# A change to a kernel

A Trainium2 kernel in raw Bass. Each change is traced through the code before it is run; then its result is given, and at the end why.

## The inputs

The reference program's inputs, by name, type and shape:

~~~text
x: float32 [16, 256, 256]
ctx_1024: float32 [16, 120, 256]
L0_attn_W_KQV: float32 [768, 256]
L0_attn_W_O: float32 [256, 256]
L0_xattn_Wq: float32 [256, 256]
L0_xattn_bq: float32 [256]
L0_xattn_Wk: float32 [256, 256]
L0_xattn_bk: float32 [256]
L0_xattn_Wv: float32 [256, 256]
L0_xattn_bv: float32 [256]
L0_xattn_Wo: float32 [256, 256]
L0_xattn_bo: float32 [256]
L0_ffn_Wq: float32 [256, 512]
L0_ffn_bq: float32 [512]
L0_ffn_K1: float32 [64, 32]
L0_ffn_K2: float32 [64, 32]
L0_ffn_W_up: float32 [16384, 256]
L0_ffn_W_down: float32 [16384, 256]
L1_attn_ocr_context: float32 [4, 512, 256]
L1_attn_Wq: float32 [256, 256]
L1_attn_bq: float32 [256]
L1_attn_Wk: float32 [256, 256]
L1_attn_bk: float32 [256]
L1_attn_Wv: float32 [256, 256]
L1_attn_bv: float32 [256]
L1_attn_Wo: float32 [256, 256]
L1_attn_bo: float32 [256]
L1_attn_ocr_bias: float32 [256]
L1_xattn_w_cq: float32 [256]
L1_xattn_b_cq: float32 []
L1_xattn_w_c: float32 [256]
L1_xattn_b_c: float32 []
L1_xattn_w_q: float32 [256]
L1_xattn_b_q: float32 []
L1_xattn_W_l: float32 [256, 1024]
L1_xattn_b_l: float32 [256]
L1_ffn_W1: float32 [8, 256, 1024]
L1_ffn_b1: float32 [8, 1024]
L1_ffn_W2: float32 [8, 1024, 256]
L1_ffn_b2: float32 [8, 256]
L1_ffn_Wr: float32 [256, 8]
L1_ffn_br: float32 [8]
~~~

## The kernel

This version passes the check below. Parts that the changes do not touch are left out, as marked.

~~~python
from contextlib import ExitStack
import concourse.bass as bass
import numpy as np
from concourse import mybir
P = 128
ALU = mybir.AluOpType
ACT = mybir.ActivationFunctionType
AX = mybir.AxisListType
F32 = mybir.dt.float32
BF16 = mybir.dt.bfloat16
U32 = mybir.dt.uint32
I32 = mybir.dt.int32
F16 = mybir.dt.float16
B, S, D = 16, 256, 256
CTX = 120
HEADS, HD = 16, 16
# ... lines 17 to 19 left out
TILES = B * TT
DC = D // P
EPS = 1e-5
def wait(eng, sem, value):
    if isinstance(value, int) and value <= 0:
        return
    eng.wait_ge(sem, value)
class Steps:
    def __init__(self, eng, sem):
        self.eng, self.sem, self.n = eng, sem, 0
    def link(self, instruction):
        self.n += 1
        instruction.then_inc(self.sem, 1)
        self.eng.wait_ge(self.sem, self.n)
# ... lines 34 to 37 left out
class Room:
# ... lines 39 to 45 left out
    def sb(self, name, shape, dt=F32):
        return self.ctx.enter_context(self.nc.sbuf_tensor(f"{self.stage}_{name}", shape, dt))
    def ps(self, name, shape, dt=F32):
        return self.ctx.enter_context(self.nc.psum_tensor(f"{self.stage}_{name}", shape, dt))
    def sem(self, name):
        self.sems.append(self.nc.alloc_semaphore(f"{self.stage}_{name}"))
        return self.sems[-1]
# ... lines 53 to 65 left out
def norm_stage(nc, name, x_all, mean, rstd):
    with ExitStack() as ctx:
# ... lines 68 to 83 left out
        def _(dve):
# ... lines 85 to 97 left out
            steps.link(nc.vector.tensor_tensor(t0[:], guess[:], guess[:], ALU.mult))
            steps.link(nc.vector.tensor_tensor(root[:], t0[:], var[:], ALU.mult))
            steps.link(nc.vector.tensor_scalar(t0[:], root[:], -0.5, 1.5, ALU.mult, ALU.add))
            steps.link(nc.vector.tensor_tensor(rstd[:], guess[:], t0[:], ALU.mult))
def attention_stage(nc, kind, x_all, mean, rstd, ident, d):
    rope = kind == "causal"
    cross = kind == "cross"
    KN = CTX if cross else P
    KT = 1 if cross else TT
# ... lines 107 to 119 stand in the diff
    qcol = {q: sum(seen[i] for i in range(q)) for q in range(TT)}
    COLS = sum(S - qfrom[k] for k in range(KT))
    REACH = 2
    near = {k: (max(0, k * P - REACH), min(S, (k + 1) * P + REACH)) for k in range(KT)}
# ... lines 124 to 131 stand in the diff
        nload = len(w) + 2
        if rope:
            tab = {n: sb(n, [P, S]) for n in ("cosq", "sinq", "cosk", "sink")}
# ... lines 135 to 141 stand in the diff
            bk = sb("bk", [P, DC])
            bv = sb("bv", [P, D])
            bo = sb("bo", [P, D])
            nload += 4
        if kind == "band":
            bias2 = sb("bias2", [P, DC])
            band = sb("band", [P, TT, S])
            nload += 2
        if cross:
            nload += 1
            ctx_sb = sb("ctx", [P, B, D])
            ctx_one = sb("ctx_one", [P, D])
# ... lines 154 to 162 stand in the diff
        nmax = sb("nmax", [P, TT, HEADS])
        nrest = sb("nrest", [CH, S])
        npart = sb("npart", [CH, 2, 3, S], BF16)
        probT = sb("probT", [P, 8, COLS])
        oq = sb("oq", [P, NQUAD, S])
# ... lines 168 to 171 left out
        qscratch = nc.dram_tensor(f"{kind}_qscratch", (2, DC, 6, P, S), BF16).ap()
        kscratch = nc.dram_tensor(f"{kind}_kscratch", (2, DC, 3, P, KS), BF16).ap()
        nscratch = nc.dram_tensor(f"{kind}_nscratch", (2, 2, 3, CH, S), BF16).ap()
        ps_p = ps("ps_p", [P, 2, 512])
# ... lines 176 to 178 left out
        ps_n = ps("ps_n", [P, 512])
        weights = sem("weights")
        ready = sem("ready")
        xn_ready = sem("xn_ready")
        xt_done = sem("xt_done")
# ... lines 184 to 189 stand in the diff
        stacked = [sem(f"stacked{c}") for c in range(DC)]
        v_done = sem("v_done")
        v_used = sem("v_used")
        s1_done = sem("s1_done")
        nmax_ready = sem("nmax_ready")
# ... lines 195 to 205 left out
        spread_done = sem("spread_done")
        on_ready = sem("on_ready")
        y_done = sem("y_done")
        y_used = sem("y_used")
        step = sem("step")
# ... lines 211 to 217 stand in the diff
                if s > 0:
                    e.factor(b, par, s - 1)
                if s == 0:
                    if there(b - 1):
                        e.turn_max(b, par, 1)
# ... lines 223 to 233 left out
                if there(b + 2):
# ... lines 235 to 238 left out
                    if s in PROJECT:
                        e.project(b + 2, par, PROJECT.index(s))
                if s == OUT and there(b - 1):
                    e.out(b - 1)
                if there(b + 1):
                    if s == VALUES:
                        e.values(b + 1, 1 - par)
                    e.find(b + 1, 1 - par, s)
                    if s == CH + 1:
                        e.turn_max(b + 1, 1 - par, 0)
                if s == STACK and there(b + 2):
                    e.stack(b + 2, par, 0)
            e.factor(b, par, HEADS - 1)
            e.end()
        def program(eng, e):
            e.norm(0)
            e.turn(0, 0)
            for j in range(NJ):
# ... lines 257 to 262 left out
            for j in range(NJ):
                e.project(1, 1, j)
            e.stack(1, 1, 0)
            for h in range(HEADS):
                e.find(0, 0, h)
                if h % CH == CH - 1:
                    e.turn_max(0, 0, h // CH)
# ... lines 270 to 296 left out
        def _(sp):
# ... lines 298 to 303 left out
            if rope:
                for n in tab:
                    sp.dma_start(tab[n][:], d[f"{n}"]).then_inc(weights, 16)
# ... lines 307 to 316 left out
                sp.dma_start(band[:], chunks(d["band"])).then_inc(weights, 16)
            def settle(sem, value):
                wait(sp, sem, value)
                sp.wait_ge(weights, 16 * nload)
            class Sync(Part):
# ... lines 322 to 327 stand in the diff
                                         part[:, j, a:a + 1, :].broadcast_to((P, slots, S))).then_inc(parts_out, 16)
                    else:
                        sp.dma_start(kscratch[par, c].rearrange("s p t -> p s t"), part[:, j, :, 0:KS]).then_inc(parts_out, 16)
                def stack(self, b, par, c):
                    settle(parts_out, OUTS * (b + 1))
# ... lines 333 to 338 stand in the diff
                                     by_head(kscratch[par, c, a:a + slots])).then_inc(stacked[c], 16)
                def turn_max(self, b, par, c):
                    settle(n_ready, 2 * b + c + 1)
                    sp.dma_start(nscratch[par, c].rearrange("a h t -> h a t"), npart[:, c, :, :]).then_inc(n_out, 16)
                    settle(n_out, 16 * (2 * b + c + 1))
                    sp.dma_start(qs[ROWS:ROWS + 3, par, c * CH:(c + 1) * CH, :], nscratch[par, c]).then_inc(n_in[c], 16)
            program(sp, Sync())
        @block.tensor
        def _(pe):
            pe.wait_ge(weights, 16 * nload)
            pe.wait_ge(ready, 1)
            def values_before(b):
                return b - 1 if not isinstance(b, int) else min(b, max(1, b - 1))
            class Tensor(Part):
                def turn(self, b, par):
                    pe.wait_ge(xn_ready, b + 1)
                    wait(pe, proj_used, NJ * b)
                    pe.wait_ge(y_used, max(1, b - 2) if isinstance(b, int) else b - 2)
                    for t in range(TT):
                        for c in range(DC):
                            mm = nc.tensor.transpose(ps_p[:, 0, c * S + t * P:c * S + (t + 1) * P],
                                                     xn[:, t, c * P:(c + 1) * P], ident[:])
                    mm.then_inc(xt_done, 1)
                    if cross:
                        wait(pe, v_used, values_before(b))
                        for c in range(DC):
                            mm = nc.tensor.transpose(ps_p[:, 1, c * CTX:(c + 1) * CTX], ctx_one[0:CTX, c * P:(c + 1) * P],
                                                     ident[0:CTX, 0:CTX])
                        mm.then_inc(xt_done, 1)
                def project(self, b, par, j):
                    if j == 0:
                        pe.wait_ge(xt_used, (2 if cross else 1) * (b + 1))
                        wait(pe, v_used, values_before(b))
                    if j >= 2:
# ... lines 373 to 383 stand in the diff
                    if isinstance(b, int) and b in (0, B - 1):
                        pe.wait_ge(proj_used, NJ * (b + 1) - (1 if b == 0 else 0))
                    else:
                        pe.wait_ge(proj_used, NJ * (b + 2) - 1)
                    wait(pe, v_used, b)
                    src = ctxT if cross else xnT
                    for k in range(KT):
                        for c in range(DC):
                            mm = nc.tensor.matmul(ps_p[0:KN, 1, k * D:(k + 1) * D], src[:, par, c, k * KN:(k + 1) * KN],
                                                  w["wv"][:, c, :], start=(c == 0), stop=(c == DC - 1))
                    mm.then_inc(v_done, 1)
                def find(self, b, par, h):
                    if h % CH == 0:
                        pe.wait_ge(stacked[h // CH], STACKED * (b + 1))
                    wait(pe, nmax_ready, HEADS * b + h - 1)
                    for q in range(TT):
                        c0, n = qcol[q], seen[q]
                        mm = nc.tensor.matmul(ps_1[:, h % 2, c0:c0 + n], qs[0:ROWS, par, h, q * P:(q + 1) * P],
                                              ks[0:ROWS, par, h, 0:n], start=True, stop=not rope)
                        if rope:
                            mm = nc.tensor.matmul(ps_1[:, h % 2, c0 + q * P:c0 + (q + 1) * P], ident16[:], mask[:, 0, :],
                                                  start=False, stop=True)
                    mm.then_inc(s1_done, 1)
                def turn_max(self, b, par, c):
                    pe.wait_ge(nmax_ready, HEADS * b + CH * (c + 1))
                    wait(pe, n_ready, 2 * b + c)
                    wait(pe, on_ready, 2 * (b - 1))
                    for t in range(TT):
                        mm = nc.tensor.transpose(ps_n[0:CH, t * P:(t + 1) * P], nmax[:, t, c * CH:(c + 1) * CH], ident[:])
                    mm.then_inc(nt_done, 1)
                def head(self, b, par, h):
                    if h % CH == 0:
                        pe.wait_ge(n_in[h // CH], 16 * (b + 1))
                    wait(pe, p_ready, HEADS * b + h - 1)
                    for k in range(KT):
                        c0, n = kcol[k], S - qfrom[k]
                        mm = nc.tensor.matmul(ps_2[0:KN, h % 2, c0:c0 + n], ks[0:ROWS + 3, par, h, k * KN:(k + 1) * KN],
                                              qs[0:ROWS + 3, par, h, qfrom[k]:S], start=True, stop=not rope)
                        if rope:
# ... lines 423 to 425 left out
                def weigh(self, b, par, j):
                    if j == 0:
                        pe.wait_ge(v_used, b + 1)
                    pe.wait_ge(b_ready if kind == "band" else p_ready, HEADS * b + 4 * j + 4)
# ... lines 430 to 446 left out
                def normalise(self, b):
                    pe.wait_ge(rr_ready, b + 1)
                    for half, bank in enumerate((ps_n, ps_o)):
                        for n in range(2):
                            mm = nc.tensor.matmul(bank[:, n * S:(n + 1) * S], spread[:, 2 * half + n, :], rr[:],
                                                  start=True, stop=True)
                        mm.then_inc(spread_done, 1)
                def out(self, b):
                    pe.wait_ge(on_ready, 2 * (b + 1))
                    pe.wait_ge(proj_used, min(NJ * (b + 4), NJ * B) if isinstance(b, int) else NJ * (b + 4))
                    pe.wait_ge(y_used, b + 1)
                    for t in range(TT):
                        for j in range(NQUAD):
                            mm = nc.tensor.matmul(ps_p[:, 0, t * D:(t + 1) * D], onT[:, j, t * P:(t + 1) * P],
# ... lines 461 to 464 left out
        def _(act):
# ... lines 466 to 468 left out
            class Scalar(Part):
                def turn(self, b, par):
                    act.wait_ge(xt_done, (2 if cross else 1) * b + 1)
                    nc.scalar.activation(xnT[:, par].rearrange("p c s -> p (c s)"), ps_p[:, 0, :], ACT.Copy).then_inc(xt_used, 1)
                    if cross:
                        act.wait_ge(xt_done, 2 * b + 2)
                        nc.scalar.activation(ctxT[:, par].rearrange("p c s -> p (c s)"), ps_p[:, 1, 0:DC * CTX],
# ... lines 476 to 481 stand in the diff
                    wait(act, parts_out, OUTS * b)
                    qk, c = JOBS[j]
                    n = S if qk == 0 else KS
                    for dst in (full[:, j % 2, 0:n], part[:, j, 0, 0:n]):
                        ins = nc.scalar.activation(dst, ps_p[:, (j + 1) % 2, 0:n], ACT.Identity,
                                                   bias=(bq, bk)[qk][:, c:c + 1], scale=(0.25, 1.0)[qk])
                    ins.then_inc(proj_used, 1)
                def values(self, b, par):
                    if not rope:
# ... lines 491 to 493 left out
                    for k in range(KT):
                        ins = nc.scalar.activation(va[:, par, k, :, 0:HD],
                                                   ps_p[:, 1, k * D:(k + 1) * D].rearrange("p (h e) -> p h e", h=HEADS),
                                                   ACT.Copy)
                    ins.then_inc(v_used, 1)
                def head(self, b, par, h):
                    act.wait_ge(s2_done, HEADS * b + h + 1)
                    wait(act, pv_done, NQUAD * b + h // 4 - 1)
                    nc.scalar.activation(probT[0:KN, h % 8, :], ps_2[0:KN, h % 2, 0:COLS], ACT.Exp).then_inc(p_ready, 1)
                def weigh(self, b, par, j):
                    act.wait_ge(pv_done, NQUAD * b + j + 1)
                    if j == 0:
                        wait(act, on_ready, 2 * b)
                    nc.scalar.activation(oq[:, j, :], ps_o[:, 0:S], ACT.Copy).then_inc(oq_ready, 1)
            program(act, Scalar())
        @block.gpsimd
        def _(pool):
# ... lines 511 to 519 stand in the diff
                    pool.wait_ge(rest_ready, NJ * b + j + 1)
                    nc.gpsimd.tensor_tensor(part[:, j, 2, 0:n], rest[:, 0:n], part[:, j, 1, 0:n],
                                            ALU.subtract).then_inc(split_ready, 1)
            program(pool, Pool())
        @block.vector
        def _(dve):
            dve.wait_ge(weights, 16 * nload)
            steps = Steps(dve, step)
            if rope:
                steps.link(nc.vector.tensor_copy(ident16[:], ident[:]))
                steps.link(nc.vector.tensor_copy(mask[:], maskf[:]))
            else:
                if kind == "band":
                    steps.link(nc.vector.tensor_tensor(bq[:], bq[:], bias2[:], ALU.add))
                steps.link(nc.vector.tensor_scalar(bq[:], bq[:], 0.25, None, ALU.mult))
            nc.vector.memset(ks[ROWS:ROWS + 3, :, :, :], 1.0).then_inc(y_used, 1)
# ... lines 536 to 538 left out
            class Vector(Part):
                def norm(self, b):
                    wait(dve, xt_done, (2 if cross else 1) * b)
                    for t in range(TT):
                        ins = nc.vector.tensor_scalar(xn[:, t, :], x_all[:, b * TT + t, :], mean[:, b * TT + t, :],
                                                      rstd[:, b * TT + t, :], ALU.subtract, ALU.mult)
                    if cross:
                        ins = nc.vector.tensor_copy(ctx_one[0:CTX, :], ctx_sb[0:CTX, b, :])
                    ins.then_inc(xn_ready, 1)
                def project(self, b, par, j):
                    if not rope:
# ... lines 550 to 565 stand in the diff
                    dve.wait_ge(v_done, b + 1)
                    wait(dve, pv_done, NQUAD * (b - 1))
                    for k in range(KT):
                        ins = nc.vector.tensor_tensor(
                            va[0:KN, par, k, :, 0:HD],
                            ps_p[0:KN, 1, k * D:(k + 1) * D].rearrange("p (h e) -> p h e", h=HEADS),
                            bv[0:KN, :].rearrange("p (h e) -> p h e", h=HEADS), ALU.add)
                    ins.then_inc(v_used, 1)
                def find(self, b, par, h):
                    dve.wait_ge(s1_done, HEADS * b + h + 1)
                    if rope:
# ... lines 577 to 579 left out
                    else:
                        ins = nc.vector.tensor_reduce(nmax[:, :, h],
                                                      ps_1[:, h % 2, 0:TT * KS].rearrange("p (q k) -> p q k", q=TT),
                                                      AX.X, ALU.max, negate=True)
                    ins.then_inc(nmax_ready, 1)
                def turn_max(self, b, par, c):
# ... lines 586 to 589 left out
                    steps.link(nc.vector.tensor_copy(high, ps_n[0:CH, 0:S]))
                    nc.vector.tensor_tensor(nrest[:], ps_n[0:CH, 0:S], high, ALU.subtract)
                    steps.link(nc.vector.tensor_tensor(middle, ps_n[0:CH, 0:S], high, ALU.subtract))
                    nc.vector.tensor_tensor(low, nrest[:], middle, ALU.subtract).then_inc(n_ready, 1)
                def factor(self, b, par, h):
                    if kind != "band":
                        return
                    dve.wait_ge(p_ready, HEADS * b + h + 1)
                    for k in range(KT):
                        lo, hi = near[k]
                        e = probT[:, h % 8, kcol[k] + lo:kcol[k] + hi]
                        ins = nc.vector.tensor_tensor(e, e, band[:, k, lo:hi], ALU.mult)
# ... lines 602 to 605 left out
                def normalise(self, b):
                    wait(dve, y_done, b)
                    for half, bank in enumerate((ps_n, ps_o)):
                        dve.wait_ge(spread_done, 2 * b + half + 1)
                        nc.vector.tensor_tensor(onT[:, 2 * half:2 * half + 2, :], oq[:, 2 * half:2 * half + 2, :],
                                                bank[:].rearrange("p (j s) -> p j s", j=2), ALU.mult).then_inc(on_ready, 1)
                def out(self, b):
                    dve.wait_ge(y_done, b + 1)
                    wait(dve, y_used, b + 1)
                    for t in range(TT):
                        src = ps_p[:, 0, t * D:(t + 1) * D]
                        if not rope:
                            steps.link(nc.vector.tensor_tensor(ytmp[:, t, :], src, bo[:], ALU.add))
                            src = ytmp[:, t, :]
                        xt = x_all[:, b * TT + t, :]
                        ins = nc.vector.tensor_tensor(xt, src, xt, ALU.add)
# ... lines 622 to 625 left out
NQ = 8
HALF = 32
# ... lines 628 to 642 left out
def peer_stage(nc, x_all, mean, rstd, ident, d):
    with ExitStack() as ctx:
        r = Room(nc, ctx, "peer")
        sb, ps, sem = r.sb, r.ps, r.sem
        SEL = NQ * TOP
        wq = sb("wq", [P, DC, 2 * NQ * HALF])
# ... lines 649 to 678 left out
        rest = sb("rest", [P, 2, P])
# ... lines 680 to 723 left out
        def _(sp):
            sp.dma_start(wq[:], d["peer_wq"].rearrange("(c p) n -> p c n", p=P)).then_inc(loaded, 16)
            for dst, name in ((bq, "peer_bq"), (keys, "peer_keys"), (iota, "iota")):
                sp.dma_start(dst[:], d[name]).then_inc(loaded, 16)
# ... lines 728 to 744 left out
        def _(pe):
# ... lines 746 to 792 left out
            def turn_uvw(t):
                pe.wait_ge(uvw_ready, t + 1)
                pe.wait_ge(q_used, min(t + 2, TILES) if isinstance(t, int) else t + 2)
# ... lines 796 to 830 left out
            def rest():
# ... lines 832 to 834 left out
        def _(act):
            act.wait_ge(loaded, 16 * NLOAD)
            def take_x(t, par):
                act.wait_ge(xt_done, t + 1)
                nc.scalar.activation(xnT[:, par, :, :].rearrange("p c s -> p (c s)"), ps_q[:, 0:DC * P],
                                     ACT.Copy).then_inc(xt_used, 1)
# ... lines 841 to 845 left out
            def take_s(t):
                act.wait_ge(s_done, t + 1)
                wait(act, halves_done, t)
                nc.scalar.activation(s[:].rearrange("p g k -> p (g k)"), ps_s[:].rearrange("p a k -> p (a k)"),
                                     ACT.Copy).then_inc(s_used, 1)
# ... lines 851 to 857 left out
            def take_code(t):
                act.wait_ge(cand_ready, t + 1)
                nc.scalar.activation(code[:].rearrange("p h n j -> p (h n) j"),
                                     cand[:, 1].rearrange("p h n -> p (h n)").unsqueeze(2).broadcast_to((P, NQ * NPAD, 2)),
                                     ACT.Copy).then_inc(code_ready, 1)
            def take_uvw(t, par):
# ... lines 864 to 868 left out
                nc.scalar.activation(wT[0:SEL, :], ps_q[0:SEL, 2 * P:3 * P], ACT.Copy).then_inc(uvw_used, 1)
# ... lines 870 to 933 left out
        def _(dve):
# ... lines 935 to 940 left out
            def norm(t):
                wait(dve, xt_done, t)
                nc.vector.tensor_scalar(xn[:], x_all[:, t, :], mean[:, t, :], rstd[:, t, :], ALU.subtract,
                                        ALU.mult).then_inc(xn_ready, 1)
# ... lines 945 to 956 left out
            def weigh(t, par, n):
# ... lines 958 to 961 left out
                nc.vector.tensor_tensor(gs, ps_w[:, n % 2, :].rearrange("p (k v) -> p v k", v=EV), gs,
                                        ALU.mult).then_inc(gw_ready, 1)
# ... lines 964 to 988 left out
            def candidates(t):
                dve.wait_ge(halves_done, t + 1)
                dst, one, two = (x.rearrange("p k h n -> p (k h) n") for x in (cand[:], ranks[:, 0], ranks[:, 1]))
                rows = 2 * NQ
# ... lines 993 to 1021 left out
            def places(t):
# ... lines 1023 to 1027 left out
                nc.vector.tensor_tensor(ew[:], tv[:, :, 0:TOP], tv[:, :, 0:1].broadcast_to((P, NQ, TOP)),
                                        ALU.subtract).then_inc(exp_in, 1)
            def lookup(t):
# ... lines 1031 to 1034 left out
                rows = eq[:].rearrange("p h k n j -> p (h k) (n j)")
# ... lines 1036 to 1099 left out
            def rest():
# ... lines 1101 to 1103 left out
def bidaf_stage(nc, x_all, mean, rstd, ident, d):
    with ExitStack() as ctx:
# ... lines 1106 to 1271 left out
        def _(act):
# ... lines 1273 to 1275 left out
            def take(z, n, b):
# ... lines 1277 to 1279 left out
                nc.scalar.activation(z.qT[:].rearrange("p c s -> p (c s)"), z.p1[:, 0:DC * CTX], ACT.Copy).then_inc(z.t_used, 1)
# ... lines 1281 to 1290 left out
            def take_prob(z, n, b):
                act.wait_ge(z.pt_done, n + 1)
                nc.scalar.activation(z.probT[0:CTX, :], z.p3[0:CTX, 0:S], ACT.Copy).then_inc(z.pt_used, 1)
            def take_a(z, n, b):
                act.wait_ge(z.a_done, n + 1)
                nc.scalar.activation(z.aT[:].rearrange("p c s -> p (c s)"), z.p0[:], ACT.Copy).then_inc(z.a_used, 1)
            each(act, [take, exps, eexp, take_prob, take_a])
        @block.vector
        def _(dve):
# ... lines 1300 to 1334 left out
            def batch_row(z, n, b):
                dve.wait_ge(z.eexp_ready, n + 1)
                steps.link(nc.vector.reciprocal(z.ei[:], z.es[:]))
                nc.vector.tensor_scalar(z.arow[:], z.erow[:], z.ei[:], None, ALU.mult).then_inc(z.arow_ready, 1)
# ... lines 1339 to 1348 left out
            def product(z, n, b):
                dve.wait_ge(z.a_used, n + 1)
                nc.vector.tensor_tensor(z.caT[:], z.aT[:], z.cT[:], ALU.mult).then_inc(z.ca_ready, 1)
# ... lines 1352 to 1364 left out
TOPE = 2
# ... lines 1366 to 1373 left out
def moe_stage(nc, x_all, mean, rstd, ident, d):
    with ExitStack() as ctx:
        r = Room(nc, ctx, "moe")
        sb, ps, sem = r.sb, r.ps, r.sem
# ... lines 1378 to 1400 left out
        slot = sb("slot", [P, TILES, TOPE], I32)
# ... lines 1402 to 1409 left out
        at = 0
# ... lines 1411 to 1420 left out
        at = 0
        full = view(at, TILES, E)
# ... lines 1423 to 1487 left out
        w1_in = [[sem(f"w1_in{p}{half}") for half in range(2)] for p in range(2)]
# ... lines 1489 to 1512 left out
        def tile_step(e, i, par, forward=(True, True), back=True):
# ... lines 1514 to 1549 left out
        def _(sp):
# ... lines 1551 to 1564 left out
            class Sync(Part):
# ... lines 1566 to 1573 left out
                def stream(self, i, par):
                    ex = sp.value_load(expert[0:1, bass.ds(2 * i + par, 1)], min_val=0, max_val=E - 1)
                    for half in range(2):
                        if not isinstance(i, int) or i > 0:
                            after(h_done, 2 * (2 * i + par - 2) + half + 1)
                        sp.dma_start(w1[:, par, half].unsqueeze(1),
                                     w1_rows[:, bass.ds(ex, 1), :, half * HB * P:(half + 1) * HB * P]).then_inc(w1_in[par][half], 16)
# ... lines 1581 to 1608 left out
        def _(pe):
            pe.wait_ge(loaded, 16 * NLOAD)
            pe.wait_ge(const_ready, 1)
            class Tensor(Part):
# ... lines 1613 to 1641 left out
                def hidden(self, i, par):
                    pe.wait_ge(xgt_used, 2 * i + par + 1)
                    for half in range(2):
                        pe.wait_ge(w1_in[par][half], 16 * (i + 1))
                        wait(pe, bias_ready, 2 * (2 * i + par) + half - 1)
# ... lines 1647 to 1685 left out
        def _(act):
            act.wait_ge(loaded, 16 * NLOAD)
            nc.scalar.activation(es[:, 0, :], ident[:, 0:1], ACT.Exp)
            class Scalar(Part):
# ... lines 1690 to 1695 left out
                def route(self, g):
# ... lines 1697 to 1700 left out
                    nc.scalar.activation(rwT[:], ps_x[0:E, :], ACT.Copy).then_inc(rwt_used, 1)
                def turn(self, i, par):
                    act.wait_ge(xgt_done, 2 * i + par + 1)
                    wait(act, h_done, 2 * (2 * i + par - 1))
                    nc.scalar.activation(xgT[:, par].rearrange("p c q -> p (c q)"), ps_x[:, 0:D], ACT.Copy).then_inc(xgt_used, 1)
                def hidden(self, i, par):
                    for half in range(2):
                        act.wait_ge(bias_ready, 2 * (2 * i + par) + half + 1)
# ... lines 1709 to 1715 left out
        def _(pool):
# ... lines 1717 to 1725 left out
            for q in range(PAIRS):
                wait(pool, sum_ready, q - 1)
                for u in range(2):
                    for k in range(TOPE):
                        nc.gpsimd.indirect_dma_start(pair[:, q % 2, u, k, :], None, y_dram,
                                                     bass.IndirectOffsetOnAxis(slot[:, 2 * q + u, k:k + 1], 0)).then_inc(paired[q % 2], 16)
        @block.vector
        def _(dve):
# ... lines 1734 to 1738 left out
            class Vector(Part):
# ... lines 1740 to 1746 left out
                def route(self, g):
# ... lines 1748 to 1754 left out
                    nc.vector.tensor_tensor(ew[:], top[:, :, 0:TOPE], top[:, :, 0:1].broadcast_to((P, GT, TOPE)),
                                            ALU.subtract).then_inc(exp_in, 1)
# ... lines 1757 to 1780 left out
                def hidden(self, i, par):
                    ex = dve.value_load(expert[0:1, bass.ds(2 * i + par, 1)], min_val=0, max_val=E - 1)
                    wait(dve, y_done, 2 * i + par - 1)
                    for half in range(2):
                        dve.wait_ge(h_done, 2 * (2 * i + par) + half + 1)
                        chunks = slice(half * HB, (half + 1) * HB)
                        nc.vector.tensor_tensor(hT[:, par, chunks, :], ps_h[:, half, :].rearrange("p (m q) -> p m q", m=HB),
                                                b1[:, ex, chunks].unsqueeze(2).broadcast_to((P, HB, P)),
# ... lines 1789 to 1797 left out
            nc.vector.tensor_scalar(steps128, iota[:, 0:MAXT], float(P), None, ALU.mult)
            nc.vector.tensor_tensor(below, iota[:, 0:E].unsqueeze(2).broadcast_to((P, E, E)),
                                    iota[:, 0:E].unsqueeze(1).broadcast_to((P, E, E)), ALU.is_gt)
            steps.link(nc.vector.tensor_copy(total, ps_h[:, 1, 0:E]))
            steps.link(nc.vector.tensor_tensor(above, total.unsqueeze(2).broadcast_to((P, E, MAXT)),
                                               steps128.unsqueeze(1).broadcast_to((P, E, MAXT)), ALU.is_gt))
            steps.link(nc.vector.tensor_reduce(ntile, above, AX.X, ALU.add))
            steps.link(nc.vector.tensor_tensor(prior, ntile.unsqueeze(1).broadcast_to((P, E, E)), below, ALU.mult))
            steps.link(nc.vector.tensor_reduce(first, prior, AX.X, ALU.add))
            steps.link(nc.vector.tensor_scalar(start, first, float(P), None, ALU.mult))
            steps.link(nc.vector.tensor_tensor(full, ps_h[:, 0, 0:TILES * E].rearrange("p (t e) -> p t e", e=E),
                                               start.unsqueeze(1).broadcast_to((P, TILES, E)), ALU.add))
            steps.link(nc.vector.tensor_tensor(picked, hot[:], full.unsqueeze(2).broadcast_to((P, TILES, TOPE, E)), ALU.mult))
            steps.link(nc.vector.tensor_reduce(slotf, picked, AX.X, ALU.add))
            steps.link(nc.vector.tensor_copy(slot[:], slotf))
            nc.vector.tensor_scalar(slot_int[:, 0], slot[:], P.bit_length() - 1, None, ALU.logical_shift_right)
            steps.link(nc.vector.tensor_scalar(slot_int[:, 1], slot[:], P - 1, None, ALU.bitwise_and))
            nc.vector.tensor_copy(tilef, slot_int[:, 0])
            steps.link(nc.vector.tensor_copy(rowf, slot_int[:, 1]))
            def place(t):
                for k in range(TOPE):
                    wait(dve, hot_used, TOPE * t + k - 1)
                    nc.vector.tensor_scalar(rowhot[:, k, :], iota[:], rowf[:, t, k:k + 1], None, ALU.is_equal)
                    nc.vector.tensor_scalar(tilehot[:, k, 0, :], iota[:, 0:JT], tilef[:, t, k:k + 1], iota[:, bass.ds(t, 1)],
                                            ALU.is_equal, ALU.mult)
                    nc.vector.tensor_scalar(tilehot[:, k, 1, :], iota[:, 0:JT], tilef[:, t, k:k + 1], pid[:],
                                            ALU.is_equal, ALU.mult).then_inc(hot_ready, 1)
# ... lines 1825 to 1827 left out
            steps.link(nc.vector.tensor_tensor(passed[0:1], iota[0:1, 0:JT].unsqueeze(2).broadcast_to((1, JT, E)),
                                               first[0:1].unsqueeze(1).broadcast_to((1, JT, E)), ALU.is_ge))
# ... lines 1830 to 1833 left out
            steps.link(nc.vector.scalar_tensor_tensor(tokf, ps_y[:, 0, 0:JT], float(P), tokf, ALU.mult, ALU.add))
# ... lines 1835 to 1838 left out
            def add(i, par):
                dve.wait_ge(xr_in[par], 16 * (i + 1))
                dve.wait_ge(paired[par], 16 * 2 * TOPE * (i + 1))
                for k in range(TOPE):
                    for u in range(2):
                        t = 4 * i + 2 * par + u
                        ins = nc.vector.scalar_tensor_tensor(xr[:, par, u, :], pair[:, par, u, k, :], weight[:, t, k:k + 1],
                                                             xr[:, par, u, :], ALU.mult, ALU.add)
# ... lines 1847 to 1853 left out
def _rows_first(np, wt):
    v = wt.reshape(wt.shape[:-1] + (DC, HEADS // DC, HD))
    return np.swapaxes(v, -1, -2).reshape(wt.shape)
def _slot_rows(np, wt):
    out = np.zeros((HEADS, SLOT, wt.shape[1]), wt.dtype)
    out[:, :HD] = wt.reshape(HEADS, HD, wt.shape[1])
# ... lines 1860 to 1877 stand in the diff
    row, col = np.arange(P)[:, None], np.arange(P)[None, :]
    c["pack"] = (row == col[:, :SLOT] % 4 * SLOT + HD).astype(f)
    c["spread"] = np.stack([row == SLOT * j + col // SLOT for j in range(4)], 1).astype(f)
    c["pid"] = np.arange(P, dtype=f)[:, None]
    c["tri"] = (row < col).astype(f)
    i = np.arange(S)
    near = np.abs(i[:, None] - i[None, :]) <= 2
    c["band"] = np.where(near, f(np.exp(0.1)), f(1.0)).astype(f)
    return c
def _lay_out(np, v):
    a = _constants(np)
# ... lines 1889 to 1896 stand in the diff
              f"{kind}_wv": v[f"{name}_Wv"].T, f"{kind}_wo": _slot_rows(np, v[f"{name}_Wo"].T),
              f"{kind}_bq": _chunk_bias(np, v[f"{name}_bq"]), f"{kind}_bk": _chunk_bias(np, v[f"{name}_bk"]),
              f"{kind}_bv": v[f"{name}_bv"], f"{kind}_bo": v[f"{name}_bo"]}
    a["band_bias"] = _chunk_bias(np, v["L1_attn_ocr_bias"])
    k1, k2 = v["L0_ffn_K1"].T, v["L0_ffn_K2"].T
    keys = np.zeros((4, HALF, 4, KEYS), k1.dtype)
    for n in range(4):
        keys[n, :, n, :] = (k1, k2)[n % 2]
    a |= {"peer_wq": v["L0_ffn_Wq"], "peer_bq": v["L0_ffn_bq"].reshape(4, P).T, "peer_keys": keys.reshape(P, 4 * KEYS),
          "peer_down": v["L0_ffn_W_down"][:EXPERTS].reshape(P, EV, D).transpose(2, 1, 0),
          "peer_up": v["L0_ffn_W_up"][:EXPERTS].reshape(P, EV, D)}
    wl = v["L1_xattn_W_l"].T
    a |= {"bidaf_wl": wl, "bidaf_bl": v["L1_xattn_b_l"],
          "bidaf_vec": np.stack([v["L1_xattn_w_cq"], v["L1_xattn_w_c"], v["L1_xattn_w_q"]]).reshape(3, DC, P).transpose(2, 0, 1),
          "bidaf_b": np.stack([v["L1_xattn_b_cq"], v["L1_xattn_b_c"], v["L1_xattn_b_q"]]).reshape(1, 3)}
    a |= {"moe_w1": v["L1_ffn_W1"], "moe_w2": v["L1_ffn_W2"], "moe_b2": v["L1_ffn_b2"], "moe_wr": v["L1_ffn_Wr"],
          "moe_br": v["L1_ffn_br"], "moe_b1": v["L1_ffn_b1"].reshape(E, HC, P).transpose(2, 0, 1)}
    return {k: np.ascontiguousarray(x) for k, x in a.items()}
def decoder(nc, d):
    with ExitStack() as ctx:
        def sb(name, shape):
            return ctx.enter_context(nc.sbuf_tensor(name, shape, F32))
# ... lines 1919 to 1935 left out
def kernel(**inputs):
    import numpy as np
    import concourse.bacc as bacc
    from concourse.bass_utils import run_bass_kernel_spmd
    arrays = {f"in_{k}": v for k, v in _lay_out(np, {k: np.asarray(v) for k, v in inputs.items()}).items()}
    nc = bacc.Bacc("TRN2", target_bir_lowering=False, num_devices=1)
    d = {k[3:]: nc.dram_tensor(k, v.shape, mybir.dt.from_np(v.dtype), kind="ExternalInput").ap() for k, v in arrays.items()}
# ... lines 1943 to 1945 left out
~~~

## The check

Each version is built for the chip and then run in the instruction-level simulator with its race detector on. The run must end, and the outputs must be finite and agree with the reference within bounds. A version can fail by a data race, a semaphore race, a deadlock, NaN or inf, wrong values, a read of memory that it has not written, or a refusal by the build. The simulator fills memory that was never written with NaN and refuses most reads of bytes that still belong to an earlier tile.

## Change 1, to the kernel above

~~~diff
--- before.py
+++ after.py
@@ -107,13 +107,15 @@
     KS = KT * KN
     NQUAD = HEADS // 4
     CH = HEADS // DC
-    JOBS = [(qk, c) for c in range(DC) for qk in range(2)]
+    JOBS = [(0, None), (1, None)] if rope else [(qk, c) for c in range(DC) for qk in range(2)]
     NJ = len(JOBS)
+    WIDE = DC * S if rope else S
+    HALFD = HD // 2
     QRUNS = [(0, 3, 0), (3, 2, 1), (5, 1, 2)]
     KRUNS = [(0, 3, 0), (3, 2, 0), (5, 1, 0)]
     OUTS = 16 * DC * (len(QRUNS) + 1)
     ROWS = 6 * HD
-    STACKED = 16 * (1 + len(KRUNS))
+    STACKED = 16 * (1 + len(KRUNS)) * (DC if rope else 1)
     qfrom = {k: (k * P if rope else 0) for k in range(KT)}
     kcol = {k: sum(S - qfrom[i] for i in range(k)) for k in range(KT)}
     seen = {q: ((q + 1) * P if rope else KS) for q in range(TT)}
@@ -124,8 +126,7 @@
     with ExitStack() as ctx:
         r = Room(nc, ctx, kind)
         sb, ps, sem = r.sb, r.ps, r.sem
-        names = ["wq", "wqs", "wk", "wks", "wv"] if rope else ["wq", "wk", "wv"]
-        w = {n: sb(n, [P, DC, D]) for n in names}
+        w = {n: sb(n, [P, DC, D]) for n in ("wq", "wk", "wv")}
         w["wo"] = sb("wo", [P, NQUAD, D])
         pack = sb("pack", [P, SLOT])
         spread = sb("spread", [P, NQUAD, P])
@@ -135,7 +136,7 @@
             ident16 = sb("ident16", [P, P], BF16)
             mask = sb("mask", [P, 2, P], BF16)
             maskf = sb("maskf", [P, 2, P])
-            rot = sb("rot", [P, 2, 2, S])
+            rot = sb("rot", [P, 2, 2, DC, S])
             nload += 5
         else:
             bq = sb("bq", [P, DC])
@@ -154,9 +155,9 @@
             ctxT = sb("ctxT", [P, 2, DC, CTX])
         xn = sb("xn", [P, TT, D])
         xnT = sb("xnT", [P, 2, DC, S])
-        full = sb("full", [P, 2, S])
-        rest = sb("rest", [P, S])
-        part = sb("part", [P, NJ, 3, S], BF16)
+        full = sb("full", [P, 2, WIDE])
+        rest = sb("rest", [P, WIDE])
+        part = sb("part", [P, NJ, 3, WIDE], BF16)
         qs = sb("qs", [P, 2, HEADS, S], BF16)
         ks = sb("ks", [P, 2, HEADS, KS], BF16)
         va = sb("va", [P, 2, KT, HEADS, SLOT])
@@ -184,6 +185,7 @@
         xt_used = sem("xt_used")
         proj_done = sem("proj_done")
         proj_used = sem("proj_used")
+        high_ready = sem("high_ready")
         rest_ready = sem("rest_ready")
         split_ready = sem("split_ready")
         parts_out = sem("parts_out")
@@ -211,7 +213,7 @@
         block = ctx.enter_context(nc.Block())
         def there(b):
             return not isinstance(b, int) or 0 <= b < B
-        PROJECT, OUT, VALUES, STACK = (2, 4, 6, 8), 10, 12, 10
+        PROJECT, OUT, VALUES, STACK = (2, 5) if rope else (2, 4, 6, 8), 10, 12, 10
         def macro(e, b, par):
             for s in range(HEADS):
                 e.head(b, par, s)
@@ -322,6 +324,17 @@
                 def project(self, b, par, j):
                     qk, c = JOBS[j]
                     settle(split_ready, NJ * b + j + 1)
+                    if rope:
+                        for e in range(DC):
+                            half = slice(e * S, (e + 1) * S)
+                            if qk == 0:
+                                for slot, slots, a in QRUNS:
+                                    sp.dma_start(qscratch[par, e, slot:slot + slots].rearrange("s p t -> p s t"),
+                                                 part[:, j, a:a + 1, half].broadcast_to((P, slots, S))).then_inc(parts_out, 16)
+                            else:
+                                sp.dma_start(kscratch[par, e].rearrange("s p t -> p s t"),
+                                             part[:, j, :, half]).then_inc(parts_out, 16)
+                        return
                     if qk == 0:
                         for slot, slots, a in QRUNS:
                             sp.dma_start(qscratch[par, c, slot:slot + slots].rearrange("s p t -> p s t"),
@@ -333,6 +346,18 @@
                     def by_head(ap):
                         return ap.rearrange("s (r h) t -> (s r) h t", h=CH)
                     mine = slice(c * CH, (c + 1) * CH)
+                    if rope:
+                        if isinstance(b, int) and b == 1:
+                            sp.wait_ge(s1_done, CH * c + 1)
+                        def rows(ap):
+                            return ap.rearrange("s (r h) t -> (s r) h t", h=HEADS)[:, mine, :]
+                        for e in range(DC):
+                            at = e * ROWS // DC
+                            sp.dma_start(qs[at:at + ROWS // DC, par, mine, :], rows(qscratch[par, e])).then_inc(stacked[c], 16)
+                            for slot, slots, a in KRUNS:
+                                sp.dma_start(ks[at + slot * HALFD:at + (slot + slots) * HALFD, par, mine, :],
+                                             rows(kscratch[par, e, a:a + slots])).then_inc(stacked[c], 16)
+                        return
                     sp.dma_start(qs[0:ROWS, par, mine, :], by_head(qscratch[par, c])).then_inc(stacked[c], 16)
                     for slot, slots, a in KRUNS:
                         sp.dma_start(ks[slot * HD:(slot + slots) * HD, par, mine, :],
@@ -373,11 +398,10 @@
                         pe.wait_ge(proj_used, NJ * b + j - 1)
                     qk, chunk = JOBS[j]
                     src, n = (ctxT, CTX) if cross and qk else (xnT, S)
-                    mine = [("wq", "wqs"), ("wk", "wks")] if rope else [("wq",), ("wk",)]
-                    for k, name in enumerate(mine[qk]):
+                    for k, part_of in enumerate(range(DC) if rope else (chunk,)):
                         for c in range(DC):
                             mm = nc.tensor.matmul(ps_p[:, (j + 1) % 2, k * S:k * S + n],
-                                                  w[name][:, c, chunk * P:(chunk + 1) * P], src[:, par, c, :],
+                                                  w[("wq", "wk")[qk]][:, c, part_of * P:(part_of + 1) * P], src[:, par, c, :],
                                                   start=(c == 0), stop=(c == DC - 1))
                     mm.then_inc(proj_done, 1)
                 def values(self, b, par):
@@ -476,6 +500,10 @@
                                              ACT.Copy).then_inc(xt_used, 1)
                 def project(self, b, par, j):
                     if rope:
+                        act.wait_ge(proj_used, NJ * b + j + 1)
+                        wait(act, split_ready, NJ * b + j - 1)
+                        wait(act, parts_out, OUTS * b)
+                        nc.scalar.activation(part[:, j, 0, :], full[:, j % 2, :], ACT.Copy).then_inc(high_ready, 1)
                         return
                     act.wait_ge(proj_done, NJ * b + j + 1)
                     wait(act, split_ready, NJ * b + j - 1)
@@ -511,9 +539,9 @@
             class Pool(Part):
                 def project(self, b, par, j):
                     qk, c = JOBS[j]
-                    n = S if qk == 0 else KS
+                    n = WIDE if qk == 0 or rope else KS
                     src, high = full[:, j % 2, 0:n], part[:, j, 0, 0:n]
-                    pool.wait_ge(proj_used, NJ * b + j + 1)
+                    pool.wait_ge(high_ready if rope else proj_used, NJ * b + j + 1)
                     wait(pool, split_ready, NJ * b + j)
                     nc.gpsimd.tensor_tensor(rest[:, 0:n], src, high, ALU.subtract)
                     nc.gpsimd.tensor_tensor(part[:, j, 1, 0:n], src, high, ALU.subtract).then_inc(rest_ready, 1)
@@ -550,16 +578,16 @@
                         return
                     dve.wait_ge(proj_done, NJ * b + j + 1)
                     qk, c = JOBS[j]
-                    bank = ps_p[:, (j + 1) % 2, :]
+                    bank = ps_p[:, (j + 1) % 2, :].rearrange("p (e t) -> p e t", e=DC)
                     cs, sn = ("cosk", "sink") if qk else ("cosq", "sinq")
                     wait(dve, proj_used, NJ * b + j - 1)
-                    nc.vector.tensor_tensor(rot[:, j % 2, 0, :], bank[:, 0:S], tab[cs][:], ALU.mult)
-                    steps.link(nc.vector.tensor_tensor(rot[:, j % 2, 1, :], bank[:, S:2 * S], tab[sn][:], ALU.mult))
+                    by_cos, by_sin = rot[:, j % 2, 0], rot[:, j % 2, 1]
+                    nc.vector.tensor_tensor(by_cos, bank, tab[cs][:].unsqueeze(1).broadcast_to((P, DC, S)), ALU.mult)
+                    steps.link(nc.vector.tensor_tensor(by_sin, bank, tab[sn][:].unsqueeze(1).broadcast_to((P, DC, S)), ALU.mult))
                     wait(dve, split_ready, NJ * b + j - 1)
-                    wait(dve, parts_out, OUTS * b)
-                    for dst in (full[:, j % 2, :], part[:, j, 0, :]):
-                        ins = nc.vector.tensor_tensor(dst, rot[:, j % 2, 0, :], rot[:, j % 2, 1, :], ALU.add)
-                    ins.then_inc(proj_used, 1)
+                    nc.vector.tensor_tensor(full[:, j % 2, 0:S], by_cos[:, 0, :], by_sin[:, 1, :], ALU.subtract)
+                    nc.vector.tensor_tensor(full[:, j % 2, S:2 * S], by_sin[:, 0, :], by_cos[:, 1, :],
+                                            ALU.add).then_inc(proj_used, 1)
                 def values(self, b, par):
                     if rope:
                         return
@@ -1860,18 +1888,16 @@
     return out.reshape(HEADS * SLOT, wt.shape[1])
 def _chunk_bias(np, b):
     return _rows_first(np, b).reshape(DC, P).T
-def _pairs_swapped(wt):
-    return wt.reshape(wt.shape[0], -1, 2)[:, :, ::-1].reshape(wt.shape)
+def _even_odd(np, wt):
+    v = wt.reshape(wt.shape[0], HEADS, HD // 2, 2)
+    return np.transpose(v, (0, 3, 2, 1)).reshape(wt.shape)
 def _constants(np):
     f = np.float32
     c = {"ident": np.eye(P, dtype=f), "iota": np.tile(np.arange(P, dtype=f), (P, 1))}
     freq = (1.0 / np.power(f(10000.0), np.arange(0, HD, 2, dtype=f) / f(HD))).astype(f)
     angle = np.arange(S, dtype=f)[None, :] * freq[:, None]
     cos, sin = np.cos(angle).astype(f), np.sin(angle).astype(f)
-    ct, st = np.zeros((HD, S), f), np.zeros((HD, S), f)
-    ct[0:HD:2], ct[1:HD:2] = cos, cos
-    st[0:HD:2], st[1:HD:2] = -sin, sin
-    ct, st = np.repeat(ct, HEADS // DC, 0), np.repeat(st, HEADS // DC, 0)
+    ct, st = np.repeat(cos, HEADS, 0), np.repeat(sin, HEADS, 0)
     c |= {"cosk": ct, "sink": st, "cosq": ct * f(0.25), "sinq": st * f(0.25)}
     far = np.full((P, P), -1e30, f)
     c["mask"] = np.concatenate([np.triu(far, 1), np.tril(far, -1)])
@@ -1889,8 +1915,7 @@
     a["x"] = v["x"]
     a["ctx"] = v["ctx_1024"]
     wk, wq, wv = (m.T for m in np.split(v["L0_attn_W_KQV"], 3, axis=0))
-    a |= {"causal_wq": _rows_first(np, wq), "causal_wk": _rows_first(np, wk), "causal_wv": wv,
-          "causal_wqs": _rows_first(np, _pairs_swapped(wq)), "causal_wks": _rows_first(np, _pairs_swapped(wk)),
+    a |= {"causal_wq": _even_odd(np, wq), "causal_wk": _even_odd(np, wk), "causal_wv": wv,
           "causal_wo": _slot_rows(np, v["L0_attn_W_O"].T)}
     for kind, name in (("cross", "L0_xattn"), ("band", "L1_attn")):
         a |= {f"{kind}_wq": _rows_first(np, v[f"{name}_Wq"].T), f"{kind}_wk": _rows_first(np, v[f"{name}_Wk"].T),
~~~

### Trace

1. Hunks in order.
- `JOBS` for rope has two jobs, so NJ = 2. `WIDE` = 512, `HALFD` = 8, `STACKED` = 16·4·2 = 128. `OUTS` stays 128.
- `wqs` and `wks` go, and `nload = len(w) + 2` follows.
- `rot` becomes [P,2,2,DC,S]; `full`, `rest` and `part` take `WIDE`.
- New semaphore `high_ready`.
- `PROJECT` = (2, 5) for rope.
- Sync `project` writes the scratch per `e`, incrementing `parts_out`.
- Sync `stack` has a new wait on `s1_done` for b == 1 and loads `qs` and `ks` per `e`.
- Tensor `project` writes both chunks into bank `(j + 1) % 2` of `ps_p`.
- Scalar `project` has a new copy from `full` to `part[:, j, 0]`.
- Pool waits on `high_ready`.
- Vector does the rotation into `full`; `wait(dve, parts_out, ...)` and the write of `part` go.
- Host: `_even_odd`, new cos and sin tables.

2. Counts. Job q issues 2·3 DMAs and job k issues 2, so 8·16 = 128 = `OUTS`. `stack` issues 2·(1+3) = 8 DMAs per `c`, so 128 = `STACKED`. Partition ranges: `at` = 0 or 48, `qs[0:48]` and `qs[48:96]`. The `ks` runs cover +0..24, +24..40 and +40..48, and a source of 3 slots × 8 rows gives 24. Shapes agree. SBUF: `rot` grows 4 KiB, `full` 2 KiB, `rest` 1 KiB, `part` stays 6 KiB, and two weights free 4 KiB. Net growth is 3 KiB; the total cannot be formed. The loop that loads `w` is left out.

3. Arithmetic. After `_even_odd`, the column is (parity, i, h), so chunk e is the parity and the partition is i·16+h. `np.repeat(cos, HEADS, 0)` gives row i·16+h = cos[i]. Even output is x0·cos − x1·sin and odd output is x0·sin + x1·cos, the same as the old `-sin, sin` tables produced. `rows` splits the partition as `(r h)` with h = 16. Row e·48 + slot·8 + r pairs q parts (0,0,0,1,1,2) with k parts (0,1,2,0,1,0), as before. The values agree.

4. Legality. Each matmul writes 256 fp32 columns at `k * S` within one 512-column bank. The two groups in a bank run one after the other, each with `start=(c == 0)`. The Trainium skill, PSUM — Partial Sum Buffer, states that the first matmul clears bits and not data, so the finished k = 0 result survives. The Vector multiplies take one PSUM input. Scalar and Pool touch SBUF only.

5. Does the bank stay guarded with NJ = 2? `if j >= 2: pe.wait_ge(proj_used, ...)` is now never reached. Job 0 writes bank 1, last read by Vector job 0 of batch b−1. `turn(b)` has `wait(pe, proj_used, NJ * b)`, which covers both jobs of b−1. Job 1 writes bank 0 after `xt_used` (awaited at j = 0). In `values(b)`, middle trips wait for `NJ * (b + 2) - 1` = 2b+3, which is job 0 of b+1, the reader of bank 1. For b = 0 the wait is 1 and for b = 15 it is 32. In `out(b-1)` at s = 10 the wait is `NJ * (b + 3)`, all jobs through b+2, issued at s = 2 and 5. Every value is reachable.

6. `full` and `part`. With n = 2b+j, Vector writes `full[:, j % 2]` after `split_ready` ≥ n−1, so Pool job n−2 is complete. That job waited on `high_ready`, which covers the Scalar read too. The Scalar copy waits on `proj_used` ≥ n+1 and `parts_out` ≥ 128·b, the wait removed from Vector. Pool's writes of parts 1 and 2 follow `high_ready`, so they inherit it. Batch b's own scratch DMAs wait on `split_ready`, which follows that copy, so for j = 0 only earlier batches can fill 128·b, and j = 1 follows it on Scalar. `rot[:, j % 2]` is rewritten after `proj_used` ≥ n−1. `steps.link` sits between the multiplies and their readers.

7. Can `stacked[c]` be met by mixed increments? Sync issues `stack(0,0,0)` with `stacked[0]` heading for 128, then `stack(1,1,0)` on the same semaphore, while Tensor `find(0,0,0)` waits `stacked[0]` ≥ 128. `settle(parts_out, 256)` is a wait on a different semaphore. The new `sp.wait_ge(s1_done, CH * c + 1)` is 1 for c = 0, and it follows `find(0,0,0)`, which has passed its wait. The printed prologue puts `stack(1, 1, 0)` before the `find` loop. On Tensor nothing printed for `project(1)` depends on `stack(1)`, so no cycle forms. For c = 1 the value is 9, that is `find(0,0,8)`, which waits on `stacked[1]` ≥ 128 and `nmax_ready` ≥ 7 only. Where `stack(b, par, 1)` is called is left out. In `macro`, `stack(b+2, par, 0)` at s = 10 waits for `parts_out`, reached through job 1 at s = 5 on Tensor, after `find(b+1, 0)` at s = 0. That orders it.

8. Does `stack(b+2, par, 0)` overwrite `qs` and `ks` heads 0..7 of parity `par` while batch b still reads them? Tensor `head(b, par, s)` reads `qs[0:ROWS + 3, par, h]` at step s = h. The DMA is issued on Sync at s = 10, but Sync's program order binds only through its waits. The printed wait is `settle(parts_out, OUTS * (b + 3))`. That needs the scratch DMAs of the last job of b+2, hence `split_ready`, `high_ready`, `proj_used` and `proj_done` of that job. In the old schedule the last job sat at s = 8, after `head(b, par, 0..8)` on Tensor. The Trainium skill, TensorE: Matmul & The Clock Gate, states that matmuls start and end in program order, so heads 0..7 were complete. Now the last job sits at s = 5, which proves only heads 0..5.

9. Do other links reach heads 6 and 7? Scalar: the copy at s = 5 follows `act.wait_ge(s2_done, HEADS * b + h + 1)` for h ≤ 5. Vector: job 1 follows `find(b+1, s)` for s ≤ 4. Other Sync waits before s = 10: `turn_max(b, par, 1)` at s = 0 waits on `n_ready` from s = 0. `turn_max(b + 1, 1 - par, 0)` at `s == CH + 1` = 9 runs `settle(n_ready, 2(b+1)+1)`. That increment comes from Vector `turn_max` at s = 9, which reads `ps_n` written by the Tensor transposes at s = 9 (`nt_done`), after `head(b, par, 9)`. The Vector wait on `nt_done` lies in left-out lines, so this link is not printed whole. The transposes' own wait `nmax_ready` shows Vector past `find(b+1, 7)`. That is printed: `dve.wait_ge(s1_done, ...)` for h = 7 needs `find(b+1,7)`, issued on Tensor after `head(b,7)`. Vector `turn_max` at s = 9 comes later in its stream, so `n_ready` implies heads 0..7 are complete. The suspicion of step 8 closes whenever `there(b + 1)` holds, and `there(b + 2)` implies it.

10. Scratch reuse. `project(b+2)` now writes both `e` of `qscratch[par]`, read by `stack(b, par, 1)` in both halves. `split_ready` for b+2 follows Tensor `project(b+2)`, which follows `find(b, 8)` of the previous `macro` (or of the prologue for b = 0), and that waited on `stacked[1]`. Batch 1 gives the same chain in `macro(0)`. The reads are complete before the write.

11. Weighing. No fault follows from the printed lines. The riskiest new access is the `stack(b+2, par, 0)` write over heads 6 and 7 after the move to `PROJECT` = (2, 5), closed by `settle(n_ready, 2 * b + c + 1)` at s = 9. Next is the prologue order on `stacked[c]`, closed by `sp.wait_ge(s1_done, CH * c + 1)`. The place of `stack(b, par, 1)` stays unseen. The forecast is a pass.

Verdict before the run: it passes the check (chance of passing: 66 in 100).

### Result

The version passed the check. It also gave the right result on a Trainium2 chip.

## Why change 1 passed

A near version failed with a semaphore race:

~~~text
SemaphoreRace: SP (I-291) increments semaphore 111:causal_stacked0 from 128 to 144 and is not ordered after PE (I-606)'s wait for it >= 128, which can be met by SP (I-260) (incremented it to 32), SP (I-261) (incremented it to 48), SP (I-262) (incremented it to 64), SP (I-263) (incremented it to 80), SP (I-264) (incremented it to 96), SP (I-265) (incremented it to 112), SP (I-266) (incremented it to 128) and also by SP (I-261) (incremented it to 48), SP (I-262) (incremented it to 64), SP (I-263) (incremented it to 80), SP (I-264) (incremented it to 96), SP (I-265) (incremented it to 112), SP (I-266) (incremented it to 128) and this update: on hardware the wait may pass after either.
~~~

From that version to this one:

~~~diff
--- before.py
+++ after.py
@@ -348,4 +348,6 @@
                     mine = slice(c * CH, (c + 1) * CH)
                     if rope:
+                        if isinstance(b, int) and b == 1:
+                            sp.wait_ge(s1_done, CH * c + 1)
                         def rows(ap):
                             return ap.rearrange("s (r h) t -> (s r) h t", h=HEADS)[:, mine, :]
~~~

The weakest place is the prologue. Sync's `stack` for batch 0 issues 2·(1+3) = 8 DMAs of 16 on `stacked[0]`, totalling `STACKED` = 128, and Tensor's `find` waits for that count. `e.stack(1, 1, 0)` increments the same semaphore, and its `settle(parts_out, OUTS * (b + 1))` does not involve `find`.

The added `sp.wait_ge(s1_done, CH * c + 1)` holds batch 1's DMAs until `s1_done` reaches 1 for c = 0. Tensor raises it only after passing its `stacked[0]` wait.

Without it, the message shows SP (I-291) taking `causal_stacked0` from 128 to 144, unordered with PE (I-606)'s wait for 128. I-291 is likely batch 1's first `qs` load, and I-606 likely the wait in `find` for batch 0, head 0.

The rule comes from the message: a wait must not be satisfiable by different sets of increments. The Trainium skill, DMA: Bandwidth & Descriptors, agrees: with two DMAs in flight on one semaphore, the later one can fill the count before the earlier has landed.

From batch 2 on, `parts_out` follows Tensor's `project` at s = 5, after `find(b + 1)` at s = 0. The non-rope branch passes without this wait; the printed lines do not show what orders it. The near version on a chip: not run.

The trace in hindsight. Step 7 decided it: it asked whether mixed increments could meet `stacked[0]` ≥ 128 and closed that with the `s1_done` wait whose absence raced. Step 11 ranked this second, behind the overwrite of heads 6 and 7. Step 5 has a false line: from batch 3 on, bank 1 is last read before job 0 not by Vector job 0 of batch b−1 but by Scalar's `values(b-2)`, which `macro` runs at s = 12, after `project(b-1)` at s = 2. The guard that covers that read is `wait(pe, v_used, values_before(b))` in Tensor's `project` at j = 0, which step 5 does not name, so its conclusion stands.

Step 7 rested on left-out lines for the position of batch 0's `stack` and of the c = 1 calls; the message's climb to 128 before I-291 fits the assumed order. Step 10 assumed the c = 1 calls too, and step 2 could not form the SBUF total. The pass settles the space and shows no race reported at those calls or on heads 6 and 7. Removing `settle(n_ready, ...)`: not run.

To carry over. When a change regroups pipeline jobs whose DMAs for consecutive batches increment one semaphore, check the prologue separately from the steady loop. The next batch's first DMA must be issued after the consumer has passed its wait for the previous batch's count, or after the DMAs which that wait counts have completed.
